# Ordering of the transport-plan stage between TensorE and VectorE in the fused Sinkhorn, attention and MoE kernel

A Trainium2 kernel in raw Bass, reviewed for correctness before it was run.

## The reference

~~~python
import numpy as np
import jax
import jax.numpy as jnp
def _softmax(x, axis=-1):
    return jax.nn.softmax(x, axis=axis)
def _gelu(x):
    return jax.nn.gelu(x, approximate=True)
def _silu(x):
    return jax.nn.silu(x)
def _sigmoid(x):
    return jax.nn.sigmoid(x)
def _layernorm(x, axis=-1, eps=1e-05):
    m = jnp.mean(x, axis=axis, keepdims=True)
    v = jnp.var(x, axis=axis, keepdims=True)
    return (x - m) / jnp.sqrt(v + eps)
def _scatter_add(tgt, idx, src, axis=0):
    return tgt.at[idx].add(src)
def _segment_sum(src, seg, n):
    return jax.ops.segment_sum(src, seg, n)
kernel_name = 'mk_adaln_attn_ffn_d1_seqx_r8_38aae3'
def setup_inputs(seed: int=0):
    np.random.seed(seed)
    _w = jnp.asarray
    def _rec_inputs():
        import jax
        import jax.numpy as jnp
        _rk = jax.random.key(seed)
        x = 0.5 + 0.2886 * jax.random.normal(jax.random.fold_in(_rk, 1), (8, 128, 128), jnp.float32)
        _lenS = 128 - jax.random.randint(jax.random.fold_in(_rk, 7), (8,), 0, max(1, 128 // 4) + 1, jnp.int32)
        _lenS2 = 128 - jax.random.randint(jax.random.fold_in(_rk, 8), (8,), 0, max(1, 128 // 4) + 1, jnp.int32)
        fside_BxS_0 = jax.random.uniform(jax.random.fold_in(_rk, 11), (8, 128), jnp.float32, 0.0, 0.999994)
        cond_1024 = jax.random.uniform(jax.random.fold_in(_rk, 12), (8, 128), jnp.float32, 0.0, 0.999943)
        return (x, fside_BxS_0, cond_1024)
    x, fside_BxS_0, cond_1024 = _rec_inputs()
    def _L0_cond_setup():
        import jax, jax.numpy as jnp
        import numpy as np
        MU = 0.1
        TOL = 1e-09
        ITERS = 30
        EPS = 1e-12
        def _sinkhorn(M, r, c):
            K = jnp.exp(-M / MU)
            K = K / jnp.maximum(K.sum(axis=(-2, -1), keepdims=True), EPS)
            r_ = r[..., None]
            c_ = c[..., None]
            u0 = r_
            u_prev0 = jnp.ones_like(u0)
            v0 = jnp.zeros_like(c_)
            def step(carry, _):
                u, u_prev, v = carry
                diff = jnp.sqrt(jnp.sum((u - u_prev) ** 2, axis=-1))
                active = jnp.max(diff) > TOL
                v_new = c_ / jnp.maximum(jnp.einsum('bnm,bnk->bmk', K, u), EPS)
                u_new = r_ / jnp.maximum(jnp.einsum('bnm,bmk->bnk', K, v_new), EPS)
                u2 = jnp.where(active, u_new, u)
                v2 = jnp.where(active, v_new, v)
                up2 = jnp.where(active, u, u_prev)
                return ((u2, up2, v2), None)
            (u, _, v), _ = jax.lax.scan(step, (u0, u_prev0, v0), None, length=ITERS + 1)
            P = u * K * jnp.swapaxes(v, -2, -1)
            return P
        key = jax.random.key(seed)
        k1, k2, k3 = jax.random.split(key, 3)
        B, N, Nc = (32, 128, 128)
        M = jax.random.uniform(k1, (B, N, Nc), dtype=jnp.float32)
        r = jax.random.uniform(k2, (B, N), dtype=jnp.float32)
        c = jax.random.uniform(k3, (B, Nc), dtype=jnp.float32)
        return {'M': M, 'r': r, 'c': c}
    _L0_cond_all = _L0_cond_setup()
    _L0_cond_in = {k: v for k, v in _L0_cond_all.items() if k in ()}
    del _L0_cond_all
    def _L0_attn_setup():
        import jax, jax.numpy as jnp
        import numpy as np
        HEAD_NUM = 16
        key = jax.random.key(seed)
        ks = jax.random.split(key, 9)
        B, S, D = (4, 256, 128)
        def xavier(k, shape):
            limit = jnp.sqrt(6.0 / (shape[0] + shape[1]))
            return jax.random.uniform(k, shape, jnp.float32, -limit, limit)
        return {'x': jax.random.normal(ks[0], (B, S, D), jnp.float32), 'Wq': xavier(ks[1], (D, D)), 'bq': jnp.zeros((D,), jnp.float32), 'Wk': xavier(ks[2], (D, D)), 'bk': jnp.zeros((D,), jnp.float32), 'Wv': xavier(ks[3], (D, D)), 'bv': jnp.zeros((D,), jnp.float32), 'Wo': xavier(ks[4], (D, D)), 'bo': jnp.zeros((D,), jnp.float32)}
    _L0_attn_all = _L0_attn_setup()
    _L0_attn_in = {k: v for k, v in _L0_attn_all.items() if k in ('Wq', 'bq', 'Wk', 'bk', 'Wv', 'bv', 'Wo', 'bo')}
    del _L0_attn_all
    def _L0_cond2_setup():
        import jax, jax.numpy as jnp
        import numpy as np
        import math
        IN_F = 128
        OUT_F = 128
        B = 16
        L = 512
        key = jax.random.key(seed)
        k1, k2, k3 = jax.random.split(key, 3)
        Efou = jax.random.normal(k1, (B, L, IN_F), dtype=jnp.float32)
        y = jax.random.normal(k2, (B, IN_F), dtype=jnp.float32)
        weight = jax.random.normal(k3, (1, OUT_F, IN_F, 1), dtype=jnp.float32)
        return {'Efou': Efou, 'y': y, 'weight': weight}
    _L0_cond2_all = _L0_cond2_setup()
    _L0_cond2_in = {k: v for k, v in _L0_cond2_all.items() if k in ('weight',)}
    del _L0_cond2_all
    def _L0_ffn_setup():
        import jax, jax.numpy as jnp
        import numpy as np
        H = 128
        I = 256
        E = 8
        B, S = (2, 512)
        EPS = 1e-05
        INIT = 0.02
        def _layernorm(x, w, b):
            mu = jnp.mean(x, axis=-1, keepdims=True)
            var = jnp.mean(jnp.square(x - mu), axis=-1, keepdims=True)
            return (x - mu) * jax.lax.rsqrt(var + EPS) * w + b
        key = jax.random.key(seed)
        ks = jax.random.split(key, 9)
        return {'hidden_states': jax.random.normal(ks[0], (B, S, H), jnp.float32), 'ln_w': jnp.ones((H,), jnp.float32), 'ln_b': jnp.zeros((H,), jnp.float32), 'router_w': jax.random.normal(ks[1], (H, E), jnp.float32) * INIT, 'gate_w': jax.random.normal(ks[2], (E, H, I), jnp.float32) * INIT, 'up_w': jax.random.normal(ks[3], (E, H, I), jnp.float32) * INIT, 'down_w': jax.random.normal(ks[4], (E, I, H), jnp.float32) * INIT, 'sh_gate': jax.random.normal(ks[5], (H, I), jnp.float32) * INIT, 'sh_up': jax.random.normal(ks[6], (H, I), jnp.float32) * INIT, 'sh_down': jax.random.normal(ks[7], (I, H), jnp.float32) * INIT}
    _L0_ffn_all = _L0_ffn_setup()
    _L0_ffn_in = {k: v for k, v in _L0_ffn_all.items() if k in ('ln_w', 'ln_b', 'router_w', 'gate_w', 'up_w', 'down_w', 'sh_gate', 'sh_up', 'sh_down')}
    del _L0_ffn_all
    return {'x': x, 'fside_BxS_0': fside_BxS_0, 'cond_1024': cond_1024, 'L0_attn_Wq': _L0_attn_in['Wq'], 'L0_attn_bq': _L0_attn_in['bq'], 'L0_attn_Wk': _L0_attn_in['Wk'], 'L0_attn_bk': _L0_attn_in['bk'], 'L0_attn_Wv': _L0_attn_in['Wv'], 'L0_attn_bv': _L0_attn_in['bv'], 'L0_attn_Wo': _L0_attn_in['Wo'], 'L0_attn_bo': _L0_attn_in['bo'], 'L0_cond2_weight': _L0_cond2_in['weight'], 'L0_ffn_ln_w': _L0_ffn_in['ln_w'], 'L0_ffn_ln_b': _L0_ffn_in['ln_b'], 'L0_ffn_router_w': _L0_ffn_in['router_w'], 'L0_ffn_gate_w': _L0_ffn_in['gate_w'], 'L0_ffn_up_w': _L0_ffn_in['up_w'], 'L0_ffn_down_w': _L0_ffn_in['down_w'], 'L0_ffn_sh_gate': _L0_ffn_in['sh_gate'], 'L0_ffn_sh_up': _L0_ffn_in['sh_up'], 'L0_ffn_sh_down': _L0_ffn_in['sh_down']}
def reference(x, fside_BxS_0, cond_1024, L0_attn_Wq, L0_attn_bq, L0_attn_Wk, L0_attn_bk, L0_attn_Wv, L0_attn_bv, L0_attn_Wo, L0_attn_bo, L0_cond2_weight, L0_ffn_ln_w, L0_ffn_ln_b, L0_ffn_router_w, L0_ffn_gate_w, L0_ffn_up_w, L0_ffn_down_w, L0_ffn_sh_gate, L0_ffn_sh_up, L0_ffn_sh_down):
    import jax
    import jax.numpy as jnp
    def _L0_cond_ref(M, r, c):
        import jax, jax.numpy as jnp
        import numpy as np
        MU = 0.1
        TOL = 1e-09
        ITERS = 30
        EPS = 1e-12
        def _sinkhorn(M, r, c):
            K = jnp.exp(-M / MU)
            K = K / jnp.maximum(K.sum(axis=(-2, -1), keepdims=True), EPS)
            r_ = r[..., None]
            c_ = c[..., None]
            u0 = r_
            u_prev0 = jnp.ones_like(u0)
            v0 = jnp.zeros_like(c_)
            def step(carry, _):
                u, u_prev, v = carry
                diff = jnp.sqrt(jnp.sum((u - u_prev) ** 2, axis=-1))
                active = jnp.max(diff) > TOL
                v_new = c_ / jnp.maximum(jnp.einsum('bnm,bnk->bmk', K, u), EPS)
                u_new = r_ / jnp.maximum(jnp.einsum('bnm,bmk->bnk', K, v_new), EPS)
                u2 = jnp.where(active, u_new, u)
                v2 = jnp.where(active, v_new, v)
                up2 = jnp.where(active, u, u_prev)
                return ((u2, up2, v2), None)
            (u, _, v), _ = jax.lax.scan(step, (u0, u_prev0, v0), None, length=ITERS + 1)
            P = u * K * jnp.swapaxes(v, -2, -1)
            return P
        return _sinkhorn(M, r, c)
    def _L0_attn_ref(x, Wq, bq, Wk, bk, Wv, bv, Wo, bo):
        import jax, jax.numpy as jnp
        import numpy as np
        HEAD_NUM = 16
        B, S, D = x.shape
        H = HEAD_NUM
        hd = D // H
        def proj(W, b):
            return (x @ W.T + b).reshape(B, S, H, hd).transpose(0, 2, 1, 3)
        Q, K, V = (proj(Wq, bq), proj(Wk, bk), proj(Wv, bv))
        scale = 1.0 / jnp.sqrt(jnp.float32(hd))
        scores = jnp.einsum('bhqd,bhkd->bhqk', Q, K) * scale
        attn = jax.nn.softmax(scores, axis=-1)
        out = jnp.einsum('bhqk,bhkd->bhqd', attn, V)
        out = out.transpose(0, 2, 1, 3).reshape(B, S, D)
        return out @ Wo.T + bo
    def _L0_cond2_ref(Efou, y, weight):
        import jax, jax.numpy as jnp
        import numpy as np
        import math
        IN_F = 128
        OUT_F = 128
        B = 16
        L = 512
        b, img_size, in_f = Efou.shape
        out_f = weight.shape[1]
        scale = 1.0 / math.sqrt(in_f)
        w = scale * weight[:, :, :, 0] * y[:, None, :]
        dnorm = jax.lax.rsqrt(jnp.sum(w * w, axis=2, keepdims=True) + 1e-08)
        w = w * dnorm
        E = Efou.reshape(b, in_f, img_size)
        x = jnp.einsum('boi,bil->bol', w, E)
        return x.reshape(b, img_size, out_f)
    def _L0_ffn_ref(hidden_states, ln_w, ln_b, router_w, gate_w, up_w, down_w, sh_gate, sh_up, sh_down):
        import jax, jax.numpy as jnp
        import numpy as np
        H = 128
        I = 256
        E = 8
        B, S = (2, 512)
        EPS = 1e-05
        INIT = 0.02
        def _layernorm(x, w, b):
            mu = jnp.mean(x, axis=-1, keepdims=True)
            var = jnp.mean(jnp.square(x - mu), axis=-1, keepdims=True)
            return (x - mu) * jax.lax.rsqrt(var + EPS) * w + b
        b, s, h = hidden_states.shape
        normed = _layernorm(hidden_states, ln_w, ln_b)
        xf = normed.reshape(-1, h)
        logits = xf @ router_w
        top_idx = jnp.argmax(logits, axis=-1)
        top_score = jax.nn.sigmoid(jnp.max(logits, axis=-1))
        def body(acc, ew):
            g, u, d, e = ew
            w = jnp.where(top_idx == e, top_score, 0.0)[:, None]
            xe = xf * w
            hmid = jax.nn.silu(xe @ g) * (xe @ u)
            return (acc + hmid @ d, None)
        routed, _ = jax.lax.scan(body, jnp.zeros_like(xf), (gate_w, up_w, down_w, jnp.arange(E)))
        shared = jax.nn.silu(xf @ sh_gate) * (xf @ sh_up) @ sh_down
        moe_out = (routed + shared).reshape(b, s, h)
        return hidden_states + moe_out
    x = x + _L0_attn_ref(_L0_cond_ref(x, fside_BxS_0, cond_1024), L0_attn_Wq, L0_attn_bq, L0_attn_Wk, L0_attn_bk, L0_attn_Wv, L0_attn_bv, L0_attn_Wo, L0_attn_bo)
    x = x + _L0_ffn_ref(_L0_cond2_ref(x, cond_1024, L0_cond2_weight), L0_ffn_ln_w, L0_ffn_ln_b, L0_ffn_router_w, L0_ffn_gate_w, L0_ffn_up_w, L0_ffn_down_w, L0_ffn_sh_gate, L0_ffn_sh_up, L0_ffn_sh_down)
    return x
_drawn_inputs = setup_inputs
def setup_inputs(seed=0):
    import zlib
    import numpy as np
    out = dict(_drawn_inputs(seed))
    spreads = {'L0_attn_bq': (0.0, 0.8),
     'L0_attn_bk': (0.0, 0.8),
     'L0_attn_bv': (0.0, 0.1),
     'L0_attn_bo': (0.0, 0.1),
     'L0_ffn_ln_w': (1.0, 0.6),
     'L0_ffn_ln_b': (0.0, 0.8)}
    factors = {'fside_BxS_0': 8.0,
     'L0_attn_Wq': 8.0,
     'L0_attn_Wk': 8.0,
     'L0_attn_Wv': 7.265,
     'L0_ffn_router_w': 8.0,
     'L0_ffn_gate_w': 8.0,
     'L0_ffn_up_w': 8.0,
     'L0_ffn_down_w': 8.0,
     'L0_ffn_sh_gate': 5.335,
     'L0_ffn_sh_up': 5.244,
     'L0_ffn_sh_down': 5.268}
    for name, (base, spread) in spreads.items():
        noise = np.random.default_rng([zlib.crc32(name.encode()), seed]).standard_normal(out[name].shape)
        drawn = base * np.exp(spread * noise) if base else spread * noise
        out[name] = jnp.asarray(drawn.astype(out[name].dtype))
    for name, factor in factors.items():
        out[name] = (out[name] * factor).astype(out[name].dtype)
    return out
~~~

## The kernel before

This version failed with a data race:

~~~text
PsumBankConflict: PSUM bank conflict (core 0): DVE READ(bank5) and the earlier PE WRITE(bank5) both use PSUM bank 5, partitions 0-31, and nothing orders them: the earlier instruction is PE instruction #533 and engine DVE is only synchronized with PE instructions through #530. Two engines may not access one 2048-byte PSUM bank within the same 32-partition quadrant at the same time, reads included and whether or not their bytes overlap (here partitions 0-127 on PE and 0-127 on DVE): the bank is one single-ported RAM per partition and the hardware does not arbitrate. On trn2 the NEFF runs to completion and NRT reports TRAINIUM_NC_ERROR_TYPE_PSUM_COLLISION (NRT_EXEC_COMPLETED_WITH_ERR, code 1004), a colliding read can return corrupted data and a colliding Activation or DVE write is mostly dropped; measured for every pairing of a PE write, an Activation read or write and a DVE read or write in one block, clean across quadrants and across banks. Order the two with a semaphore wait, or put them on different banks. (neuron-cc's scheduler fences such pairs, in a pass concourse does not run; Tile serializes the accesses to each PSUM bank.)
Prior Instruction I-560 :  PE Matmult wait:S[diag_ready]>=4 out=[dt.float32@bank5_set+384:[[512, 128], [1, 128]]] in=[dt.float32@diag_set+384:[[1024, 128], [1, 128]], dt.float32@kr_set+384:[[1024, 128], [1, 128]]] start_tensor_calc=True stop_tensor_calc=True tile_size=(128, 128) tile_position=(0, 0)  update:S[plan_mm]++1
[cut]
~~~

~~~python
from contextlib import ExitStack
import numpy as np
import concourse.bass as bass
from concourse import mybir
F32 = mybir.dt.float32
BF16 = mybir.dt.bfloat16
I32 = mybir.dt.int32
ALU = mybir.AluOpType
ACT = mybir.ActivationFunctionType
AX = mybir.AxisListType
P = 128
B = 8
H = 16
HD = P // H
HG = 4
G = H // HG
HB = B // 2
E = 8
FF = 256
FC = FF // P
NT = 512
STEPS = 31
MU = 0.1
TOL = 1e-9
EPS = 1e-12
LN_EPS = 1e-5
DN_EPS = 1e-8
def adaln_attn_ffn(nc, x, xT, r, c, wqT, wkT, wvT, woT, bias_cols, bo, modT, router, gate_up, down, out):
    with ExitStack() as ctx:
        def sb(name, shape, dt=F32):
            return ctx.enter_context(nc.sbuf_tensor(name, shape, dt))
        def sem(name):
            return ctx.enter_context(nc.semaphore(name))
        x_sb = sb("x_sb", [P, B, P])
        xT_sb = sb("xT_sb", [P, B, P])
        r_sb = sb("r_sb", [P, B])
        c_sb = sb("c_sb", [P, B])
        wqT_sb = sb("wqT_sb", [P, P])
        wkT_sb = sb("wkT_sb", [P, P])
        wvT_sb = sb("wvT_sb", [P, P])
        woT_sb = sb("woT_sb", [P, P])
        cols = sb("cols", [P, 5])
        bo_row = sb("bo_row", [P, P])
        modT_sb = sb("modT_sb", [P, P])
        router_sb = sb("router_sb", [P, E])
        gu_sb = sb("gu_sb", [P, E + 1, 2 * FF])
        down_sb = sb("down_sb", [P, E + 1, FC, P])
        ident = sb("ident", [P, P])
        ones = sb("ones", [P, P])
        head_of = sb("head_of", [P, H])
        quad = sb("quad", [P, HG])
        bias_q = sb("bias_q", [P, HG + 1])
        bias_k = sb("bias_k", [P, HG])
        pick = sb("pick", [B * E, B * E, P], BF16)
        order = sb("order", [P, E])
        kr = sb("kr", [P, B, P])
        kcT = sb("kcT", [P, B, P])
        rowsum = sb("rowsum", [P, B])
        total = sb("total", [P, B])
        inv_total = sb("inv_total", [P, B])
        rs = sb("rs", [P, B])
        cs = sb("cs", [P, B])
        inv = sb("inv", [P, 2, B])
        kept = sb("kept", [P, 2, B])
        clamped = sb("clamped", [P, 2, B])
        u_now = sb("u_now", [P, B])
        u_prev = sb("u_prev", [P, B])
        u_diff = sb("u_diff", [P, B])
        moved = sb("moved", [P, B])
        moved_any = sb("moved_any", [P, 1])
        active = sb("active", [P, 1])
        diag = sb("diag", [P, B, P])
        vcol = sb("vcol", [P, B])
        planT = sb("planT", [P, B, P])
        qT = sb("qT", [P, B, P])
        kT_head = sb("kT_head", [P, HG, B, P])
        v9 = sb("v9", [P, B, H, HD + 1])
        neg_max = sb("neg_max", [P, 2, HG])
        shifted = sb("shifted", [P, 2, HG, P])
        probs = sb("probs", [P, 2, HG, P])
        probsT = sb("probsT", [P, 2, HG, P])
        inv_den = sb("inv_den", [P, H])
        o_sb = sb("o_sb", [P, P])
        oT_sb = sb("oT_sb", [P, P])
        x2 = sb("x2", [P, B, P])
        wmodT = sb("wmodT", [P, B, P])
        mod_sq = sb("mod_sq", [P, P])
        c_sq = sb("c_sq", [P, B])
        dnorm = sb("dnorm", [P, B])
        h_sb = sb("h_sb", [P, B, P])
        stats = sb("stats", [P, B, 6])
        mv = sb("mv", [P, B, 2])
        rstd = sb("rstd", [P, B])
        xn = sb("xn", [P, B, P])
        xfT = sb("xfT", [P, B, P])
        best = sb("best", [P, B])
        hit = sb("hit", [P, B, E])
        hit2 = sb("hit2", [P, B, E])
        first = sb("first", [P, B])
        score = sb("score", [P, B])
        gate = sb("gate", [P, B, E])
        gateT = sb("gateT", [B * E, P], F32)
        gateT3 = sb("gateT3", [B * E, 3, P], BF16)
        gate_rest = sb("gate_rest", [B * E, 2, P])
        xeT = sb("xeT", [P, 2, NT])
        silu = sb("silu", [P, 2, NT])
        hmid = sb("hmid", [P, 2, NT])
        moeT = sb("moeT", [P, B, P])
        y_sb = sb("y_sb", [P, B, P])
        bank = [ctx.enter_context(nc.psum_tensor(f"bank{i}", [P, 512], F32)) for i in range(8)]
        xt_in = sem("xt_in")
        x_in = sem("x_in")
        small_in = sem("small_in")
        w_in = sem("w_in")
        ffn_in = sem("ffn_in")
        const_made = sem("const_made")
        const2_made = sem("const2_made")
        exp_done = sem("exp_done")
        total_mm = sem("total_mm")
        dve_step = sem("dve_step")
        kernels_made = sem("kernels_made")
        w_mm = [sem(f"w_mm{i}") for i in range(2)]
        z_mm = [sem(f"z_mm{i}") for i in range(2)]
        clamp_done = sem("clamp_done")
        iw_ready = [sem(f"iw_ready{i}") for i in range(2)]
        iz_ready = [sem(f"iz_ready{i}") for i in range(2)]
        u_taken = sem("u_taken")
        pool_step = sem("pool_step")
        moved_ready = sem("moved_ready")
        moved_mm = sem("moved_mm")
        any_done = sem("any_done")
        active_done = sem("active_done")
        diag_ready = sem("diag_ready")
        plan_mm = sem("plan_mm")
        plan_ready = sem("plan_ready")
        proj_mm = sem("proj_mm")
        qk_act = sem("qk_act")
        k_dve = sem("k_dve")
        v_ready = sem("v_ready")
        bias_made = sem("bias_made")
        mod_ready = sem("mod_ready")
        norm_in = sem("norm_in")
        norm_sqrt = sem("norm_sqrt")
        kept_done = sem("kept_done")
        commit_open = sem("commit_open")
        flags_open = sem("flags_open")
        s_mm = sem("s_mm")
        max_done = sem("max_done")
        shift_done = sem("shift_done")
        prob_done = sem("prob_done")
        pt_mm = sem("pt_mm")
        pt_ready = sem("pt_ready")
        o_mm = sem("o_mm")
        tail_mm = sem("tail_mm")
        tail_sb = sem("tail_sb")
        act_tail = sem("act_tail")
        dn_mm = sem("dn_mm")
        ln_mm = sem("ln_mm")
        ln_sb = sem("ln_sb")
        logit_mm = sem("logit_mm")
        score_exp = sem("score_exp")
        gate_ready = sem("gate_ready")
        gateT_mm = sem("gateT_mm")
        gate3_ready = sem("gate3_ready")
        mask_mm = sem("mask_mm")
        xe_ready = sem("xe_ready")
        gu_mm = sem("gu_mm")
        silu_done = sem("silu_done")
        hmid_ready = sem("hmid_ready")
        down_mm = sem("down_mm")
        moe_sb = sem("moe_sb")
        moe_mm = sem("moe_mm")
        y_ready = sem("y_ready")
        out_done = sem("out_done")
        block = ctx.enter_context(nc.Block())
        N_SMALL = 4
        N_W = 6
        def evac(act, t):
            act.wait_ge(pt_mm, t + 1)
            if t >= 2:
                act.wait_ge(o_mm, t - 1)
            nc.scalar.activation(probsT[:, t % 2], bank[2 + t % 2][:], ACT.Copy).then_inc(pt_ready, 1)
        def down_product(pe, mm, k):
            e, half, ch = k // (2 * FC), k // FC % 2, k % FC
            pe.wait_ge(hmid_ready, k + 1)
            mm(bank[6 + half][:], down_sb[:, e, ch, :], hmid[:, k % 2, :], start=(e == 0 and ch == 0),
               stop=(e == E and ch == FC - 1)).then_inc(down_mm, 1)
        @block.sync
        def _(sp):
            sp.dma_start(x_sb[:], x.rearrange("b n m -> n b m")).then_inc(x_in, 16)
            for t, s in ((r_sb, r), (c_sb, c), (cols, bias_cols), (modT_sb, modT)):
                sp.dma_start(t[:], s).then_inc(small_in, 16)
            for t, s in ((wqT_sb, wqT), (wkT_sb, wkT), (wvT_sb, wvT), (woT_sb, woT), (router_sb, router)):
                sp.dma_start(t[:], s).then_inc(w_in, 16)
            sp.dma_start(bo_row[:], bo.partition_broadcast(P)).then_inc(w_in, 16)
            sp.dma_start(gu_sb[:], gate_up).then_inc(ffn_in, 16)
            sp.dma_start(down_sb[:], down).then_inc(ffn_in, 16)
            for b in range(B):
                sp.wait_ge(y_ready, b + 1)
                sp.dma_start(out[b], y_sb[:, b, :]).then_inc(out_done, 16)
            sp.wait_ge(out_done, 16 * B)
        @block.gpsimd
        def _(pool):
            g = nc.gpsimd
            g.memset(ident[:], 0.0).then_inc(pool_step, 1)
            g.memset(head_of[:], 1.0).then_inc(pool_step, 1)
            g.memset(pick[:], 0.0).then_inc(pool_step, 1)
            g.memset(u_prev[:], 1.0).then_inc(pool_step, 1)
            g.memset(ones[:], 1.0).then_inc(const_made, 1)
            pool.wait_ge(pool_step, 4)
            g.affine_select(out=ident[:], in_=ident[:], compare_op=ALU.not_equal, fill=1.0, base=0,
                            pattern=[[-1, P]], channel_multiplier=1).then_inc(const_made, 1)
            g.affine_select(out=head_of[:], in_=head_of[:], compare_op=ALU.is_ge, fill=0.0, base=0,
                            pattern=[[-HD, H]], channel_multiplier=1).then_inc(pool_step, 1)
            pool.wait_ge(pool_step, 5)
            g.affine_select(out=head_of[:], in_=head_of[:], compare_op=ALU.is_ge, fill=0.0, base=HD - 1,
                            pattern=[[HD, H]], channel_multiplier=-1).then_inc(const2_made, 1)
            g.affine_select(out=pick[:], in_=pick[:], compare_op=ALU.not_equal, fill=1.0, base=0,
                            pattern=[[-1, B * E], [0, P]], channel_multiplier=1).then_inc(const2_made, 1)
            g.memset(v9[:], 1.0).then_inc(const2_made, 1)
            g.iota(order[:], pattern=[[-1, E]], base=E, channel_multiplier=0,
                   allow_small_or_imprecise_dtypes=True).then_inc(const2_made, 1)
            base = 6
            pool.wait_ge(small_in, 16 * N_SMALL)
            g.tensor_scalar(mod_sq[:], modT_sb[:], float(P) ** -0.5, None, ALU.mult).then_inc(pool_step, 1)
            g.tensor_tensor(c_sq[:], c_sb[:], c_sb[:], ALU.mult).then_inc(mod_ready, 1)
            pool.wait_ge(pool_step, base)
            g.tensor_tensor(mod_sq[:], mod_sq[:], mod_sq[:], ALU.mult).then_inc(mod_ready, 1)
            pool.wait_ge(small_in, 16 * N_SMALL)
            with g.Fori(0, STEPS) as i:
                for half in range(2):
                    pool.wait_ge(iz_ready[half], i + 1)
                g.tensor_tensor(u_now[:], r_sb[:], inv[:, 1, :], ALU.mult).then_inc(u_taken, 1)
                pool.wait_ge(u_taken, i + 1)
                g.tensor_tensor(u_diff[:], u_now[:], u_prev[:], ALU.subtract).then_inc(pool_step, 1)
                pool.wait_ge(pool_step, i * 3 + (base + 1))
                g.tensor_tensor(u_diff[:], u_diff[:], u_diff[:], ALU.mult).then_inc(pool_step, 1)
                g.tensor_copy(u_prev[:], u_now[:]).then_inc(pool_step, 1)
                pool.wait_ge(pool_step, i * 3 + (base + 3))
                pool.wait_ge(moved_mm, i)
                pool.sem_inc(flags_open, 1)
                g.tensor_scalar(moved[:], u_diff[:], TOL * TOL, None, ALU.is_gt).then_inc(moved_ready, 1)
            pool.wait_ge(w_in, 16 * N_W)
            for b in range(B):
                g.tensor_tensor(x_sb[:, b, :], x_sb[:, b, :], bo_row[:], ALU.add).then_inc(mod_ready, 1)
                g.tensor_scalar(wmodT[:, b, :], modT_sb[:], c_sb[:, b:b + 1], float(P) ** -0.5, ALU.mult,
                                ALU.mult).then_inc(mod_ready, 1)
        @block.scalar
        def _(act):
            act.dma_start(xT_sb[:], xT.rearrange("b m n -> m b n")).then_inc(xt_in, 16)
            for b in range(B):
                act.wait_ge(x_in, 16)
                nc.scalar.activation(kr[:, b, :], x_sb[:, b, :], ACT.Exp, scale=-1.0 / MU,
                                     accum_out=rowsum[:, b:b + 1]).then_inc(exp_done, 1)
            for b in range(B):
                act.wait_ge(xt_in, 16)
                nc.scalar.activation(kcT[:, b, :], xT_sb[:, b, :], ACT.Exp, scale=-1.0 / MU).then_inc(exp_done, 1)
            act.wait_ge(norm_in, 1)
            nc.scalar.activation(dnorm[:], dnorm[:], ACT.Sqrt).then_inc(norm_sqrt, 1)
            act.wait_ge(bias_made, 2)
            for half in range(2):
                bs = slice(HB * half, HB * half + HB)
                act.wait_ge(proj_mm, 2 * half + 1)
                nc.scalar.activation(qT[:, bs, :], bank[2 * half][:], ACT.Identity, bias=bias_q[:, HG:HG + 1],
                                     scale=float(HD) ** -0.5).then_inc(qk_act, 1)
                act.wait_ge(proj_mm, 2 * half + 2)
                for hh in range(2):
                    nc.scalar.activation(kT_head[:, hh, bs, :], bank[2 * half + 1][:], ACT.Identity,
                                         bias=bias_k[:, hh:hh + 1], scale=quad[:, hh:hh + 1]).then_inc(qk_act, 1)
            def tail(b):
                act.wait_ge(tail_mm, 3 * b + 1)
                nc.scalar.activation(oT_sb[:], bank[5][:, 0:P], ACT.Identity, bias=cols[:, 2:3]).then_inc(act_tail, 1)
            for t in range(B * G):
                act.wait_ge(shift_done, t + 1)
                if t >= 2:
                    act.wait_ge(pt_mm, t - 1)
                nc.scalar.activation(probs[:, t % 2], shifted[:, t % 2], ACT.Exp).then_inc(prob_done, 1)
                if t >= 1:
                    evac(act, t - 1)
                if t >= 6 and (t - 6) % G == 0:
                    tail((t - 6) // G)
            evac(act, B * G - 1)
            tail(B - 1)
            act.wait_ge(ln_sb, 1)
            nc.scalar.activation(rstd[:], mv[:, :, 1], ACT.Sqrt).then_inc(act_tail, 1)
            act.wait_ge(ln_sb, 2 + 2 * B + 1)
            nc.scalar.activation(score[:], best[:], ACT.Exp, scale=-1.0).then_inc(score_exp, 1)
            k = 0
            for e in range(E + 1):
                for half in range(2):
                    for ch in range(FC):
                        act.wait_ge(gu_mm, 2 * k + 1)
                        if k >= 2:
                            act.wait_ge(hmid_ready, k - 1)
                        nc.scalar.activation(silu[:, k % 2, :], bank[2 + k % 2][:], ACT.Silu).then_inc(silu_done, 1)
                        k += 1
        @block.tensor
        def _(pe):
            mm = nc.tensor.matmul
            pe.wait_ge(const_made, 2)
            pe.wait_ge(exp_done, B)
            mm(bank[0][:, 0:B], ones[:], rowsum[:], start=True, stop=True).then_inc(total_mm, 1)
            pe.wait_ge(mod_ready, 2)
            mm(bank[5][:, 0:B], mod_sq[:], c_sq[:], start=True, stop=True).then_inc(dn_mm, 1)
            pe.wait_ge(kernels_made, 2 * B)
            with pe.Fori(0, STEPS) as i:
                for half in range(2):
                    pe.wait_ge(iz_ready[half], i + 1)
                    for b in range(HB * half, HB * half + HB):
                        last = mm(bank[half][:, b:b + 1], kr[:, b, :], inv[:, 1, b:b + 1], start=True, stop=True)
                    last.then_inc(w_mm[half], 1)
                pe.wait_ge(moved_ready, i + 1)
                pe.wait_ge(any_done, i)
                mm(bank[4][:, 0:B], ones[:], moved[:], start=True, stop=True).then_inc(moved_mm, 1)
                for half in range(2):
                    pe.wait_ge(iw_ready[half], i + 1)
                    for b in range(HB * half, HB * half + HB):
                        last = mm(bank[2 + half][:, b:b + 1], kcT[:, b, :], inv[:, 0, b:b + 1], start=True, stop=True)
                    last.then_inc(z_mm[half], 1)
            for b in range(B):
                pe.wait_ge(diag_ready, b + 1)
                mm(bank[5 + b // HB][:, P * (b % HB):P * (b % HB) + P], kr[:, b, :], diag[:, b, :],
                   start=True, stop=True).then_inc(plan_mm, 1)
            for half in range(2):
                bs = slice(HB * half, HB * half + HB)
                pe.wait_ge(plan_ready, HB * half + HB)
                mm(bank[2 * half][:], wqT_sb[:], planT[:, bs, :], start=True, stop=True).then_inc(proj_mm, 1)
                mm(bank[2 * half + 1][:], wkT_sb[:], planT[:, bs, :], start=True, stop=True).then_inc(proj_mm, 1)
            for half in range(2):
                for b in range(HB * half, HB * half + HB):
                    last = mm(bank[7 if half else 4][:, P * (b % HB):P * (b % HB) + P], planT[:, b, :], wvT_sb[:],
                              start=True, stop=True)
                last.then_inc(proj_mm, 1)
            pe.wait_ge(qk_act, 6)
            pe.wait_ge(k_dve, 4)
            def scores(t):
                b, q = divmod(t, G)
                rows = slice(32 * q, 32 * q + 32)
                if t >= 2:
                    pe.wait_ge(shift_done, t - 1)
                mm(bank[t % 2][:], qT[rows, b, :], kT_head[rows, :, b, :], start=True, stop=True).then_inc(s_mm, 1)
            def transposes(t):
                pe.wait_ge(prob_done, t + 1)
                if t >= 2:
                    pe.wait_ge(pt_ready, t - 1)
                for hh in range(HG):
                    last = nc.tensor.transpose(bank[2 + t % 2][:, P * hh:P * hh + P], probs[:, t % 2, hh, :], ident[:])
                last.then_inc(pt_mm, 1)
            def weighted(t):
                b, q = divmod(t, G)
                pe.wait_ge(pt_ready, t + 1)
                if t == 0:
                    pe.wait_ge(v_ready, 2)
                if q == 0 and b >= 2:
                    pe.wait_ge(tail_sb, 4 * (b - 2) + 1)
                for hh in range(HG):
                    h = HG * q + hh
                    last = mm(bank[4 + 3 * (b % 2)][:, (HD + 1) * h:(HD + 1) * (h + 1)], probsT[:, t % 2, hh, :], v9[:, b, h, :],
                              start=True, stop=True)
                last.then_inc(o_mm, 1)
            def tail(b, part):
                if part == 0:
                    pe.wait_ge(tail_sb, 4 * b + 1)
                    nc.tensor.transpose(bank[5][:, 0:P], o_sb[:], ident[:]).then_inc(tail_mm, 1)
                if part == 1:
                    pe.wait_ge(act_tail, b + 1)
                    mm(bank[6][:, 0:P], oT_sb[:], woT_sb[:], start=True, stop=True).then_inc(tail_mm, 1)
                if part == 2:
                    pe.wait_ge(tail_sb, 4 * b + 2)
                    if b == 0:
                        pe.wait_ge(mod_ready, 2 + 2 * B)
                    mm(bank[5][:, 0:P], wmodT[:, b, :], x2[:, b, :], start=True, stop=True).then_inc(tail_mm, 1)
            scores(0)
            scores(1)
            for t in range(B * G):
                transposes(t)
                if t >= 1:
                    weighted(t - 1)
                if t + 2 < B * G:
                    scores(t + 2)
                if t >= 5 and (t - 5) % G < 3:
                    tail((t - 5) // G, (t - 5) % G)
            weighted(B * G - 1)
            for part in range(3):
                tail(B - 1, part)
            for b in range(B):
                pe.wait_ge(ln_sb, 2 + b + 1)
                if b >= 2:
                    pe.wait_ge(ln_sb, 2 + B + b - 1)
                nc.tensor.transpose(bank[b % 2][:, 0:P], xn[:, b, :], ident[:]).then_inc(ln_mm, 1)
            for b in range(B):
                pe.wait_ge(ln_sb, 2 + B + b + 1)
                last = mm(bank[4][:, E * b:E * b + E], xfT[:, b, :], router_sb[:], start=True, stop=True)
            last.then_inc(logit_mm, 1)
            pe.wait_ge(gate_ready, 1)
            nc.tensor.transpose(bank[4][0:B * E, 0:P], gate[:].rearrange("p b e -> p (b e)"), ident[:]).then_inc(gateT_mm, 1)
            pe.wait_ge(gate3_ready, 3)
            def mask(k):
                e, half = divmod(k, 2)
                if k >= 2:
                    pe.wait_ge(xe_ready, k - 1)
                for b in range(HB * half, HB * half + HB):
                    o = P * (b % HB)
                    for part in range(3):
                        last = mm(bank[k % 2][:, o:o + P], pick[:, E * b + e, :], gateT3[:, part, :],
                                  start=(part == 0), stop=(part == 2))
                last.then_inc(mask_mm, 1)
            mask(0)
            k = 0
            for e in range(E + 1):
                for half in range(2):
                    n = 2 * e + half
                    if n + 1 < 2 * E:
                        mask(n + 1)
                    if e < E:
                        pe.wait_ge(xe_ready, n + 1)
                        src = xeT[:, n % 2, :]
                    else:
                        src = xfT[:, HB * half:HB * half + HB, :]
                    for ch in range(FC):
                        if k >= 2:
                            pe.wait_ge(silu_done, k - 1)
                            pe.wait_ge(hmid_ready, k - 1)
                        mm(bank[2 + k % 2][:], gu_sb[:, e, P * ch:P * ch + P], src, start=True, stop=True).then_inc(gu_mm, 1)
                        mm(bank[4 + k % 2][:], gu_sb[:, e, FF + P * ch:FF + P * ch + P], src,
                           start=True, stop=True).then_inc(gu_mm, 1)
                        if k >= 1:
                            down_product(pe, mm, k - 1)
                        k += 1
            down_product(pe, mm, k - 1)
            for b in range(B):
                pe.wait_ge(moe_sb, b // HB + 1)
                if b >= 2:
                    pe.wait_ge(y_ready, b - 1)
                nc.tensor.transpose(bank[b % 2][:, 0:P], moeT[:, b, :], ident[:]).then_inc(moe_mm, 1)
        @block.vector
        def _(dve):
            v = nc.vector
            count = [0]
            def done(ins):
                count[0] += 1
                ins.then_inc(dve_step, 1)
                dve.wait_ge(dve_step, count[0])
            dve.wait_ge(small_in, 16 * N_SMALL)
            v.memset(kept[:, 0, :], 0.0)
            v.memset(kept[:, 1, :], 1.0)
            v.memset(active[:], 1.0)
            done(v.memset(inv[:], 1.0))
            dve.wait_ge(total_mm, 1)
            done(v.tensor_scalar(total[:], bank[0][:, 0:B], EPS, None, ALU.max))
            done(v.reciprocal(inv_total[:], total[:]))
            v.tensor_tensor(rs[:], r_sb[:], inv_total[:], ALU.mult)
            done(v.tensor_tensor(cs[:], c_sb[:], inv_total[:], ALU.mult))
            for b in range(B):
                v.tensor_scalar(kr[:, b, :], kr[:, b, :], rs[:, b:b + 1], None, ALU.mult).then_inc(kernels_made, 1)
            for b in range(B):
                dve.wait_ge(exp_done, B + b + 1)
                v.tensor_scalar(kcT[:, b, :], kcT[:, b, :], cs[:, b:b + 1], None, ALU.mult).then_inc(kernels_made, 1)
            dve.wait_ge(dn_mm, 1)
            v.tensor_scalar(dnorm[:], bank[5][:, 0:B], DN_EPS, None, ALU.add).then_inc(norm_in, 1)
            for half in range(2):
                v.memset(inv[:, 1, HB * half:HB * half + HB], 1.0).then_inc(iz_ready[half], 1)
            with dve.Fori(0, STEPS) as i:
                for half in range(2):
                    bs = slice(HB * half, HB * half + HB)
                    dve.wait_ge(w_mm[half], i + 1)
                    v.tensor_scalar(clamped[:, 0, bs], bank[half][:, bs], EPS, None, ALU.max).then_inc(clamp_done, 1)
                    dve.wait_ge(clamp_done, i * 4 + (half + 1))
                    v.reciprocal(inv[:, 0, bs], clamped[:, 0, bs]).then_inc(iw_ready[half], 1)
                dve.wait_ge(moved_mm, i + 1)
                v.tensor_reduce(moved_any[:], bank[4][:, 0:B], AX.X, ALU.max).then_inc(any_done, 1)
                dve.wait_ge(any_done, i + 1)
                v.tensor_scalar(active[:], moved_any[:], 0.5, active[:], ALU.is_gt, ALU.mult).then_inc(active_done, 1)
                dve.wait_ge(u_taken, i + 1)
                for half in range(2):
                    bs = slice(HB * half, HB * half + HB)
                    dve.wait_ge(z_mm[half], i + 1)
                    v.tensor_scalar(clamped[:, 1, bs], bank[2 + half][:, bs], EPS, None, ALU.max).then_inc(clamp_done, 1)
                    dve.wait_ge(clamp_done, i * 4 + (half + 3))
                    v.reciprocal(inv[:, 1, bs], clamped[:, 1, bs]).then_inc(iz_ready[half], 1)
                dve.wait_ge(active_done, i + 1)
                dve.wait_ge(iz_ready[0], i + 2)
                dve.wait_ge(iz_ready[1], i + 2)
                dve.sem_inc(commit_open, 1)
                v.copy_predicated(kept[:].rearrange("p k b -> p (k b)"),
                                  active[:].bitcast(I32).broadcast_to([P, 2 * B]),
                                  inv[:].rearrange("p k b -> p (k b)")).then_inc(kept_done, 1)
            dve.wait_ge(kept_done, STEPS)
            done(v.tensor_tensor(vcol[:], c_sb[:], kept[:, 0, :], ALU.mult))
            for b in range(B):
                v.tensor_scalar(diag[:, b, :], ident[:], kept[:, 1, b:b + 1], None, ALU.mult).then_inc(diag_ready, 1)
            for b in range(B):
                dve.wait_ge(plan_mm, b + 1)
                v.tensor_scalar(planT[:, b, :], bank[5 + b // HB][:, P * (b % HB):P * (b % HB) + P],
                                vcol[:, b:b + 1], None, ALU.mult).then_inc(plan_ready, 1)
            dve.wait_ge(w_in, 16 * N_W)
            dve.wait_ge(const2_made, 4)
            done(v.tensor_reduce(quad[:], head_of[:].rearrange("p (q h) -> p h q", q=G), AX.X, ALU.add))
            v.tensor_scalar(bias_q[:, HG:HG + 1], cols[:, 0:1], float(HD) ** -0.5, None, ALU.mult).then_inc(bias_made, 1)
            v.tensor_scalar(bias_k[:], quad[:], cols[:, 1:2], None, ALU.mult).then_inc(bias_made, 1)
            dve.wait_ge(bias_made, 2)
            dve.wait_ge(norm_sqrt, 1)
            v.reciprocal(dnorm[:], dnorm[:]).then_inc(bias_made, 1)
            for half in range(2):
                bs = slice(HB * half, HB * half + HB)
                dve.wait_ge(qk_act, 3 * half + 3)
                for hh in range(2, HG):
                    v.tensor_scalar(kT_head[:, hh, bs, :], bank[2 * half + 1][:], quad[:, hh:hh + 1],
                                    bias_k[:, hh:hh + 1], ALU.mult, ALU.add).then_inc(k_dve, 1)
            for half in range(2):
                bs = slice(HB * half, HB * half + HB)
                dve.wait_ge(proj_mm, 5 + half)
                v.tensor_copy(v9[:, bs, :, 0:HD], bank[7 if half else 4][:].rearrange("p (b h d) -> p b h d", b=HB, h=H)
                              ).then_inc(v_ready, 1)
            def softmax_front(t):
                dve.wait_ge(s_mm, t + 1)
                v.tensor_reduce(neg_max[:, t % 2], bank[t % 2][:].rearrange("p (h k) -> p h k", h=HG), AX.X, ALU.max,
                                negate=True).then_inc(max_done, 1)
                dve.wait_ge(max_done, t + 1)
                if t >= 2:
                    dve.wait_ge(prob_done, t - 1)
                v.tensor_tensor(shifted[:, t % 2], bank[t % 2][:].rearrange("p (h k) -> p h k", h=HG),
                                neg_max[:, t % 2].unsqueeze(2).broadcast_to([P, HG, P]), ALU.add).then_inc(shift_done, 1)
            def tail(b, part):
                if part == 0:
                    dve.wait_ge(o_mm, G * (b + 1))
                    o = bank[4 + 3 * (b % 2)][:, 0:H * (HD + 1)].rearrange("p (h d) -> p h d", h=H)
                    done(v.reciprocal(inv_den[:], o[:, :, HD]))
                    if b:
                        dve.wait_ge(tail_mm, 3 * (b - 1) + 1)
                    v.tensor_tensor(o_sb[:].rearrange("p (h d) -> p h d", h=H), o[:, :, 0:HD],
                                    inv_den[:].unsqueeze(2).broadcast_to([P, H, HD]), ALU.mult).then_inc(tail_sb, 1)
                if part == 1:
                    dve.wait_ge(tail_mm, 3 * b + 2)
                    if b == 0:
                        dve.wait_ge(mod_ready, 2 + 2 * B)
                    v.tensor_tensor(x2[:, b, :], bank[6][:, 0:P], x_sb[:, b, :], ALU.add).then_inc(tail_sb, 1)
                if part == 2:
                    dve.wait_ge(tail_mm, 3 * b + 3)
                    v.tensor_scalar(h_sb[:, b, :], bank[5][:, 0:P], dnorm[:, b:b + 1], None, ALU.mult).then_inc(tail_sb, 1)
                    dve.wait_ge(tail_sb, 4 * b + 3)
                    v.bn_stats(stats[:, b, :], h_sb[:, b, :]).then_inc(tail_sb, 1)
            for t in range(B * G):
                softmax_front(t)
                if t >= 5 and (t - 5) % G < 3:
                    tail((t - 5) // G, (t - 5) % G)
            for part in range(3):
                tail(B - 1, part)
            dve.wait_ge(tail_sb, 4 * B)
            for b in range(B):
                last = v.bn_aggr(mv[:, b, :], stats[:, b, :])
            done(last)
            v.tensor_scalar(mv[:, :, 1], mv[:, :, 1], LN_EPS, None, ALU.add).then_inc(ln_sb, 1)
            dve.wait_ge(act_tail, B + 1)
            v.reciprocal(rstd[:], rstd[:]).then_inc(ln_sb, 1)
            dve.wait_ge(ln_sb, 2)
            for b in range(B):
                v.tensor_scalar(xn[:, b, :], h_sb[:, b, :], mv[:, b, 0:1], rstd[:, b:b + 1], ALU.subtract,
                                ALU.mult).then_inc(ln_sb, 1)
            for b in range(B):
                dve.wait_ge(ln_mm, b + 1)
                v.tensor_scalar(xfT[:, b, :], bank[b % 2][:, 0:P], cols[:, 3:4], cols[:, 4:5], ALU.mult,
                                ALU.add).then_inc(ln_sb, 1)
            logits = bank[4][:, 0:B * E].rearrange("p (b e) -> p b e", b=B)
            dve.wait_ge(logit_mm, 1)
            v.tensor_reduce(best[:], logits, AX.X, ALU.max).then_inc(ln_sb, 1)
            dve.wait_ge(ln_sb, 2 + 2 * B + 1)
            done(v.tensor_tensor(hit[:], logits, best[:].unsqueeze(2).broadcast_to([P, B, E]), ALU.is_equal))
            done(v.tensor_tensor(hit2[:], hit[:], order[:].unsqueeze(1).broadcast_to([P, B, E]), ALU.mult))
            done(v.tensor_reduce(first[:], hit2[:], AX.X, ALU.max))
            done(v.tensor_tensor(hit[:], hit2[:], first[:].unsqueeze(2).broadcast_to([P, B, E]), ALU.is_equal))
            dve.wait_ge(score_exp, 1)
            done(v.tensor_scalar(score[:], score[:], 1.0, None, ALU.add))
            done(v.reciprocal(score[:], score[:]))
            v.tensor_tensor(gate[:], hit[:], score[:].unsqueeze(2).broadcast_to([P, B, E]), ALU.mult).then_inc(gate_ready, 1)
            dve.wait_ge(gateT_mm, 1)
            v.tensor_copy(gateT3[:, 0, :], bank[4][0:B * E, 0:P]).then_inc(gate3_ready, 1)
            done(v.tensor_copy(gateT[:], bank[4][0:B * E, 0:P]))
            dve.wait_ge(gate3_ready, 1)
            done(v.tensor_tensor(gate_rest[:, 0, :], gateT[:], gateT3[:, 0, :], ALU.subtract))
            v.tensor_copy(gateT3[:, 1, :], gate_rest[:, 0, :]).then_inc(gate3_ready, 1)
            dve.wait_ge(gate3_ready, 2)
            done(v.tensor_tensor(gate_rest[:, 1, :], gate_rest[:, 0, :], gateT3[:, 1, :], ALU.subtract))
            v.tensor_copy(gateT3[:, 2, :], gate_rest[:, 1, :]).then_inc(gate3_ready, 1)
            def masked(n):
                half = n % 2
                dve.wait_ge(mask_mm, n + 1)
                if n >= 2:
                    dve.wait_ge(gu_mm, 4 * (n - 1))
                v.tensor_tensor(xeT[:, n % 2, :], bank[n % 2][:],
                                xfT[:, HB * half:HB * half + HB, :].rearrange("p b t -> p (b t)"),
                                ALU.mult).then_inc(xe_ready, 1)
            masked(0)
            k = 0
            for n in range(2 * (E + 1)):
                if n + 1 < 2 * E:
                    masked(n + 1)
                for ch in range(FC):
                    dve.wait_ge(silu_done, k + 1)
                    dve.wait_ge(gu_mm, 2 * k + 2)
                    if k >= 2:
                        dve.wait_ge(down_mm, k - 1)
                    v.tensor_tensor(hmid[:, k % 2, :], bank[4 + k % 2][:], silu[:, k % 2, :], ALU.mult).then_inc(hmid_ready, 1)
                    k += 1
            for half in range(2):
                dve.wait_ge(down_mm, k - (FC if half == 0 else 0))
                v.tensor_copy(moeT[:, HB * half:HB * half + HB, :],
                              bank[6 + half][:].rearrange("p (b t) -> p b t", b=HB)).then_inc(moe_sb, 1)
            for b in range(B):
                done(v.tensor_tensor(y_sb[:, b, :], x2[:, b, :], h_sb[:, b, :], ALU.add))
                dve.wait_ge(moe_mm, b + 1)
                v.tensor_tensor(y_sb[:, b, :], bank[b % 2][:, 0:P], y_sb[:, b, :], ALU.add).then_inc(y_ready, 1)
def kernel(**inputs):
    import concourse.bacc as bacc
    from concourse.bass_utils import run_bass_kernel_spmd
    a = {k: np.asarray(t) for k, t in inputs.items()}
    gate_up = np.concatenate([np.concatenate([a["L0_ffn_gate_w"], a["L0_ffn_up_w"]], axis=2),
                              np.concatenate([a["L0_ffn_sh_gate"], a["L0_ffn_sh_up"]], axis=1)[None]])
    down = np.concatenate([a["L0_ffn_down_w"], a["L0_ffn_sh_down"][None]])
    laid = {
        "x": a["x"],
        "xT": a["x"].transpose(0, 2, 1),
        "r": a["fside_BxS_0"].T,
        "c": a["cond_1024"].T,
        "wqT": a["L0_attn_Wq"].T,
        "wkT": a["L0_attn_Wk"].T,
        "wvT": a["L0_attn_Wv"].T,
        "woT": a["L0_attn_Wo"].T,
        "bias_cols": np.stack([a["L0_attn_bq"], a["L0_attn_bk"], a["L0_attn_bv"], a["L0_ffn_ln_w"],
                               a["L0_ffn_ln_b"]], axis=1),
        "bo": a["L0_attn_bo"],
        "modT": a["L0_cond2_weight"][0, :, :, 0].T,
        "router": a["L0_ffn_router_w"],
        "gate_up": gate_up.transpose(1, 0, 2),
        "down": down.reshape(E + 1, FC, P, P).transpose(2, 0, 1, 3),
    }
    laid = {f"{k}_dram": np.ascontiguousarray(t) for k, t in laid.items()}
    nc = bacc.Bacc("TRN2", target_bir_lowering=False, num_devices=1)
    args = [nc.dram_tensor(k, t.shape, mybir.dt.from_np(t.dtype), kind="ExternalInput").ap() for k, t in laid.items()]
    args.append(nc.dram_tensor("out_dram", (B, P, P), F32, kind="ExternalOutput").ap())
    adaln_attn_ffn(nc, *args)
    got = run_bass_kernel_spmd(nc, [laid], core_ids=[0])
    return got.results[0]["out_dram"]
~~~

## The change

After the Sinkhorn loop, TensorE forms the transposed plan of each batch by multiplying the scaled kernel with a diagonal matrix, four batches to a PSUM bank. VectorE then scales each result by `vcol` into `planT`, which feeds the Q, K and V projections. The change makes VectorE wait until all four products of a bank are complete before it reads the first, so that one engine at a time uses the bank. The two banks still overlap: bank 5 is evacuated while bank 6 is filled.

~~~diff
--- before.py
+++ after.py
@@ -489,9 +489,9 @@
             done(v.tensor_tensor(vcol[:], c_sb[:], kept[:, 0, :], ALU.mult))
             for b in range(B):
                 v.tensor_scalar(diag[:, b, :], ident[:], kept[:, 1, b:b + 1], None, ALU.mult).then_inc(diag_ready, 1)
             for b in range(B):
-                dve.wait_ge(plan_mm, b + 1)
+                dve.wait_ge(plan_mm, HB * (b // HB + 1))
                 v.tensor_scalar(planT[:, b, :], bank[5 + b // HB][:, P * (b % HB):P * (b % HB) + P],
                                 vcol[:, b:b + 1], None, ALU.mult).then_inc(plan_ready, 1)
             dve.wait_ge(w_in, 16 * N_W)
             dve.wait_ge(const2_made, 4)
~~~

## The check

The check is the build for the chip, then a run in the instruction-level simulator with its race detector on. The run must end, and the outputs must be finite and agree with the reference within bounds. The ways it can end:

A. it passes
B. a data race: two accesses to the same memory (SBUF, PSUM or DRAM) that nothing orders, a PSUM bank conflict among them
C. a semaphore race: a wait that different increments can meet, or an increment or clear that is not ordered with a wait and can change what the wait sees
D. deadlock or hang: instructions wait on each other for ever, whether the build finds the cycle, the simulator stops, or the run times out
E. NaN or inf turns up in an output or on the way
F. wrong values: finite, but they differ from the reference by more than the check allows
G. a read of memory that was never written or still holds another tile's data, or an access out of bounds
H. the build refuses the kernel: no space, an operand or instruction that the hardware rules do not allow, or a check of the builder such as low-precision accumulation
I. the chip stops the program with an error

## The review, before the run

**Changed wait.** PE writes bank 5 for b=0..3 and bank 6 for b=4..7, each with `.then_inc(plan_mm, 1)`. `dve.wait_ge(plan_mm, HB * (b // HB + 1))` gives 4 for b=0..3 and 8 for b=4..7. DVE therefore reads bank 5 only after its last write, while PE is on bank 6. PE needs only `diag_ready`, all eight increments of which DVE issues before this loop, so there is no cycle. The reported conflict is closed.

**Projection banks.** Half 0 waits for `plan_ready` 4 and writes banks 0 and 1 while DVE reads bank 6. The V products use banks 4 and 7. DVE reads bank 1 or 3 only after `qk_act` reaches 3 or 6, so ACT has finished with it. Safe.

**Attention.**
- Scores alternate banks 0 and 1 behind `shift_done` t-1. Transposes alternate banks 2 and 3 behind `pt_ready` t-1.
- Weighted sums use banks 4 and 7 behind `tail_sb` 4(b-2)+1.
- Tail banks 5 and 6 are protected by `tail_sb` 4b+1, `act_tail` b+1 and `tail_sb` 4b+2. Four `tail_sb` increments per batch give 32, which matches `4 * B`.
- The waits of trips t=5, 6 and 7 across PE, ACT and DVE were followed and always point to earlier work.

**Router and MoE.**
- `ln_sb` runs 1, 2, 3..10, 11..18, 19, as waited.
- Masks wait for `xe_ready` k-1, and `xeT` reuse waits for `gu_mm` 4(n-1).
- Gate and up banks wait for `silu_done` and `hmid_ready` k-1.
- Down products accumulate in banks 6 and 7, one group per bank, so no `start=True` clears another group.
- The final reads use 34 and 36 of the 36 `down_mm` increments. Safe.

**Numerics.** The scalings of `kr` and `kcT`, the transposed plan, the V bias applied after normalisation, first-index argmax through `order`, and the three-way bf16 split of the gates all match the reference.

**Loaded weights: least trust.** SP loads `wqT_sb`, `wkT_sb`, `wvT_sb`, `woT_sb`, `router_sb` and `bo_row` on `w_in`, six DMAs making 96. It loads `gu_sb` and `down_sb` on `ffn_in`, two DMAs making 32.

The tensor block contains no wait on either semaphore. Its first weight read is `mm(bank[2 * half][:], wqT_sb[:], planT[:, bs, :], ...)`, preceded by `pe.wait_ge(plan_ready, HB * half + HB)`. An indirect order would need DVE or Pool to have waited for `w_in` before signalling PE:
- DVE's `dve.wait_ge(w_in, 16 * N_W)` stands after the whole `planT` loop, so `plan_ready` 4 and 8 carry no knowledge of `w_in`.
- Pool waits for `w_in` only after its loop. PE first consumes a later Pool signal at `pe.wait_ge(mod_ready, 2 + 2 * B)`, in the attention tail.
- `small_in` covers other DMAs.

Q, K and V projections therefore read three weight tiles with no edge from their DMA writes. `woT_sb` and `router_sb` are covered later through `k_dve`. The expert weights are worse: no engine waits for `ffn_in`, yet PE reads `gu_sb` and `down_sb`.

The page "DMA: Bandwidth & Descriptors" of the Trainium skill says that only the full semaphore count shows that a DMA's data has landed. In simulated time these loads should finish during the 31 Sinkhorn trips, so values would be right and nothing would hang. A detector that follows ordering rather than time should still object, first at the Q projection. The previous run stopped before this point, so it says nothing in the code's favour. The remaining doubt is whether the detector tracks load DMAs against PE reads this strictly.

Chances: A 0.25, B 0.65, C 0.02, D 0.02, E 0.01, F 0.03, G 0.01, H 0.005, I 0.005.

Forecast: B

## The result

The version failed with a data race.

~~~text
RaceCondition: Single-core race (core 0)
READ(wqT_sb) without proper synchronization with prior op WRITE(wqT_sb) that updates w_in to 16, but this READ only waited on w_in >= 0. The prior op is SDMA packets on HWDGE queue of SP (qSPDynamicHW) engines 0,1,2,3,4,5,6,7,8,9,10,11,12,13,14,15 (#5 on engine 0).
Prior Instruction I-57 :  SP DMACopy out=[dt.float32@wqT_sb_set:[[128, 128], [1, 128]]] in=[dt.float32@wqT_dram_set:[[128, 128], [1, 128]]] queue=qSPDynamicHW mode=Copy oob_is_err=True cce_op=AluOpType.bypass single_packet=False ant_dge_precooked=True  update:S[w_in]+=16
Current Instruction I-570 :  PE Matmult wait:S[plan_ready]>=4 out=[dt.float32@bank0_set:[[512, 128], [1, 512]]] in=[dt.float32@planT_set:[[1024, 128], [1, 512]], dt.float32@wqT_sb_set:[[128, 128], [1, 128]]] start_tensor_calc=True stop_tensor_calc=True tile_size=(128, 128) tile_position=(0, 0)  update:S[proj_mm]++1
~~~

## The repair

A later version passed the same check. Against the failing version:

~~~diff
--- before.py
+++ after.py
@@ -321,6 +321,7 @@
                 pe.wait_ge(diag_ready, b + 1)
                 mm(bank[5 + b // HB][:, P * (b % HB):P * (b % HB) + P], kr[:, b, :], diag[:, b, :],
                    start=True, stop=True).then_inc(plan_mm, 1)
+            pe.wait_ge(w_in, 16 * N_W)
             for half in range(2):
                 bs = slice(HB * half, HB * half + HB)
                 pe.wait_ge(plan_ready, HB * half + HB)
@@ -406,6 +407,7 @@
                                   start=(part == 0), stop=(part == 2))
                 last.then_inc(mask_mm, 1)
             mask(0)
+            pe.wait_ge(ffn_in, 32)
             k = 0
             for e in range(E + 1):
                 for half in range(2):
~~~

## Which parts matter

Each of these was run through the same check:

- only the part of the repair at lines 324 to 324 (from `for half in range(2):`) of the failing version: failed with a data race ("RaceCondition: Single-core race (core 0) / READ(gu_sb) without proper synchronization with prior op WRITE(gu_sb) that updates ffn_in to 16, but this READ only waited on ffn_in >= 0. The prior op is SDMA packets on HWDGE queue of SP (qSPDynamicHW) engines 0,1,2,3,4,5,6,7,8,9,10,11,12,13,14,15 (#11 on engine 0). / Prior Instruction I-63 :  SP DMACopy out=[dt.float32@gu_sb_set:[[4608, 128], [1, 4608]]] in=[dt.float32@gate_up_dram_set:[[4608, 128], [1, 4608]]] queue=qSPDynamicHW mode=Copy oob_is_err=True cce_op=AluOpType.bypass single_packet=False ant_dge_pr")
- only the part of the repair at lines 409 to 409 (from `k = 0`) of the failing version: failed with a data race, as before

## Why

**The fault.** SP starts the weight loads with `for t, s in ((wqT_sb, wqT), (wkT_sb, wkT), (wvT_sb, wvT), (woT_sb, woT), (router_sb, router)):`, each adding 16 to `w_in`. `bo_row` adds a sixth 16, so the full count is 96. `gu_sb` and `down_sb` add 32 to `ffn_in`. The tensor block waits on neither semaphore.

**How the message arises.** The reported write is DMA #5 of the SP queue. Counting from zero, SP issues x, r, c, cols and modT as #0 to #4, so #5 is `wqT_sb`, the first load on `w_in`. That matches "updates w_in to 16".

The reported read waits for `S[plan_ready]>=4` and writes bank 0. That is the half 0 trip of the projection loop, `mm(bank[2 * half][:], wqT_sb[:], planT[:, bs, :], ...)`.

`plan_ready` comes from DVE's `planT` loop. DVE's own `dve.wait_ge(w_in, 16 * N_W)` stands after that loop, so the signal carries no knowledge of the load. Pool waits for `w_in` after its Sinkhorn loop, and the next Pool signal that PE consumes is `pe.wait_ge(mod_ready, 2 + 2 * B)`, in the attention tail. Hence "this READ only waited on w_in >= 0".

**What the change did.** The new `plan_mm` wait has nothing to do with this race. The weight reads were equally unordered in the version before, whose run stopped earlier on the bank 5 conflict. In this run PE reached a matmul that needs `plan_ready` 4, so the four DVE reads of bank 5 got through. The later version keeps the new wait and passes.

**The repair.** `pe.wait_ge(w_in, 16 * N_W)` before the projection loop makes PE wait for all six loads. That orders `wqT_sb`, `wkT_sb` and `wvT_sb` directly. `woT_sb` and `router_sb` were already ordered by the code: PE passes `pe.wait_ge(k_dve, 4)`, which DVE signals after its own `w_in` wait.

`pe.wait_ge(ffn_in, 32)` after `mask(0)` precedes the first read of `gu_sb`. It also precedes the first read of `down_sb`, which comes later in `down_product`. Two loads of 16 make 32.

Both lines are true orderings on the full counts, not a way of silencing the check. SP issues these loads without waiting for anything, so neither wait can form a cycle.

**The runs of parts.** With the `w_in` wait alone, the run fails on `READ(gu_sb)`, against DMA #11 of the SP queue, which by the same count is `gu_sb`. With the `ffn_in` wait alone, it fails as before. Both lines are needed, for two separate instances of one omission.

**Not settled.** No run shows whether any byte was stale when read, since the tool stops on missing order. No run restores the old `plan_mm` wait beside the repair.

## On a chip

The race is real on a chip, since nothing holds PE back until the loads of `wqT_sb`, `wkT_sb`, `wvT_sb`, `gu_sb` and `down_sb` land; a late load would give silently wrong Q, K or V projections or expert products. The Trainium skill's page "DMA: Bandwidth & Descriptors" says that only the full semaphore count means the data has landed. The code starts the loads at the beginning and reads them after 31 Sinkhorn trips, so in practice they would probably have landed by then; nothing shown measures this.

## The review in hindsight

The review named the right letter, the right cause and the first place it would show. The deciding step was to look past the corrected bank wait and list, for each load semaphore, which engine waits on it. It found that "The tensor block contains no wait on either semaphore."

It then closed the indirect routes, noting that DVE's `w_in` wait "stands after the whole `planT` loop" and that PE consumes no Pool signal later than Pool's `w_in` wait before the attention tail. It also saw that `ffn_in` has no waiter at all, and the run with only the `w_in` wait then failed on the read of `gu_sb`.

Its remark that the earlier run "stopped before this point" was sound: a first failure does not vouch for code behind it.

One statement is not worked out: "In simulated time these loads should finish during the 31 Sinkhorn trips" has no numbers behind it and no run confirms it. It did not affect the forecast, which rested on order rather than on time.

## What to carry to other kernels

When a fix removes the first reported fault, check the code behind it afresh, because the stopped run never tested it. For each DMA semaphore, list the engines that read the loaded tiles, and find for each a wait on the full count or a chain of signals that starts after such a wait. A wait that another engine makes later than the signal it sends gives no order through that signal. A semaphore that is incremented and never waited on is worth a search by name.
